# A change to a kernel

A Trainium2 kernel in Tile. Each change is traced through the code before it is run; then its result is given, and at the end why.

## The inputs

From the reference program:

~~~python
kernel_name = 'mk_cond_resid_d2_seqx_r2_135c8f'
~~~

The reference program's inputs, by name, type and shape:

~~~text
x: float32 [64, 128, 2048]
itok_B_0_15: int32 [64]
itok_B_78_3631: int32 [64]
L0_cond_weights: float32 [16, 128, 128]
L1_cond_log_dt: float32 [128]
L1_cond_C: float32 [128, 64, 2]
L1_cond_log_A_real: float32 [128, 64]
L1_cond_A_imag: float32 [128, 64]
L1_cond_D: float32 [128]
~~~

## The kernel

This version passes the check below.

~~~python
import math
from contextlib import ExitStack
import numpy as np
import concourse.bass as bass
import concourse.tile as tile
from concourse import mybir
from concourse._compat import with_exitstack
from concourse.masks import make_identity
F32 = mybir.dt.float32
I32 = mybir.dt.int32
AF = mybir.ActivationFunctionType
ALU = mybir.AluOpType
PSUM = bass.MemoryType.PSUM
DRAM = bass.MemoryType.DRAM
P = 128
MAGIC = 12582912.0
MAGIC12 = 3072.0
TWO_PI = 6.283185
INV_2PI = 1.0 / (2.0 * math.pi)
INV_2PI_HI = round(INV_2PI * 2**14) / 2**14
INV_2PI_LO = INV_2PI - INV_2PI_HI
LN2_HI = round(math.log(2.0) * 2**14) / 2**14
LN2_LO = math.log(2.0) - LN2_HI
LOG2E = 1.0 / math.log(2.0)
DRE, FHI, FLO, PHI = range(4)
AMP, NAMPX, LR, LI = range(4)
NPAR = 4
Q = 128
SEGS = (1024, 1024)
TP = 4
ATAN = [
    c / (4 * math.pi)
    for c in (
        0.9999993329,
        -0.3332985605,
        0.1994653599,
        -0.1390853351,
        0.0964200441,
        -0.0559098861,
        0.0218612288,
        -0.0040540580,
    )
]
def _weave(*chains):
    chains = list(chains)
    while chains:
        for chain in list(chains):
            if chain in chains and next(chain, chain) is chain:
                chains = [c for c in chains if c is not chain]
            yield
def _exp(V, out, x, k, ki):
    V.tensor_scalar(x, x, -87.0, 88.0, ALU.max, ALU.min)
    yield
    V.tensor_scalar(k, x, LOG2E, MAGIC, ALU.mult, ALU.add)
    yield
    V.tensor_scalar(k, k, MAGIC, None, ALU.subtract)
    yield
    V.scalar_tensor_tensor(x, k, -LN2_HI, x, ALU.mult, ALU.add)
    yield
    V.scalar_tensor_tensor(x, k, -LN2_LO, x, ALU.mult, ALU.add)
    yield
    V.tensor_scalar(out, x, 1.0 / math.factorial(8), None, ALU.mult)
    yield
    V.tensor_scalar(ki, k, 127.0, float(2**23), ALU.add, ALU.mult)
    for d in range(7, 0, -1):
        V.scalar_tensor_tensor(out, out, 1.0 / math.factorial(d), x, ALU.add, ALU.mult)
        yield
    V.scalar_tensor_tensor(out, out, 1.0, ki.bitcast(F32), ALU.add, ALU.mult)
    yield
class _Parameters:
    def __init__(self, nc, pool, psp, wk, ident, log_dt, c_in, log_a_real, a_imag):
        self.nc, self.V, self.psp, self.wk, self.ident = nc, nc.vector, psp, wk, ident
        N = self.N = a_imag.shape[1]
        self.pool = pool
        self.logs = self.new("logs", N + 1)
        nc.scalar.dma_start(self.logs[:, 0:1], log_dt.rearrange("(h o) -> h o", o=1))
        nc.scalar.dma_start(self.logs[:, 1 : N + 1], log_a_real)
        self.aim = self.new("aim")
        nc.scalar.dma_start(self.aim, a_imag)
        self.cc = pool.tile([P, N, 2], F32, tag="cc", name="cc")
        nc.scalar.dma_start(self.cc, c_in)
        self.exps = self.new("exps", N + 1)
        self.dre, self.dim = self.new("dre"), self.new("dim")
        self.fhi, self.flo = self.new("fhi"), self.new("flo")
        self.turns = pool.tile([P, 2, 2, N], F32, tag="turns", name="turns")
        self.trig = pool.tile([P, 2, 2, N], F32, tag="trig", name="trig")
        self.half = self.new("half")
        self.em, self.mag, self.den = self.new("em"), self.new("mag"), self.new("den")
        self.ar, self.ai = self.new("ar"), self.new("ai")
        self.gr, self.gi = self.new("gr"), self.new("gi")
        self.phi = pool.tile([P, 2, N], F32, tag="phi", name="phi")
        self.turn1 = pool.tile([P, 2, N], F32, tag="turn1", name="turn1")
    def new(self, name, n=None, dtype=F32):
        return self.pool.tile([P, n or self.N], dtype, tag=name, name=name)
    def rates(self):
        N, V = self.N, self.V
        yield from _exp(V, self.exps, self.logs, self.new("xl_k", N + 1), self.new("xl_ki", N + 1, I32))
        dt = self.exps[:, 0:1]
        V.tensor_scalar(self.dim, self.aim, dt, None, ALU.mult)
        yield
        V.tensor_scalar(self.dre, self.exps[:, 1 : N + 1], dt, -1.0, ALU.mult, ALU.mult)
        yield
    def frequencies(self):
        V, dim, fhi, flo, turns = self.V, self.dim, self.fhi, self.flo, self.turns
        hi, lo = self.new("hi"), self.new("lo")
        tk = self.pool.tile([P, 2, self.N], F32, tag="tk", name="tk")
        V.tensor_scalar(lo, dim, 4097.0, None, ALU.mult)
        yield
        V.tensor_scalar(fhi, dim, INV_2PI, MAGIC12, ALU.mult, ALU.add)
        V.tensor_tensor(hi, lo, dim, ALU.subtract)
        yield
        V.tensor_scalar(fhi, fhi, MAGIC12, None, ALU.subtract)
        V.tensor_tensor(hi, lo, hi, ALU.subtract)
        yield
        V.tensor_scalar(turns[:, 0, 0, :], fhi, 1.0, None, ALU.mult)
        V.tensor_scalar(turns[:, 0, 1, :], fhi, float(Q), None, ALU.mult)
        V.tensor_tensor(lo, dim, hi, ALU.subtract)
        yield
        V.scalar_tensor_tensor(flo, hi, INV_2PI_HI, fhi, ALU.mult, ALU.subtract)
        V.tensor_scalar(tk, turns[:, 0], MAGIC, MAGIC, ALU.add, ALU.subtract)
        yield
        V.scalar_tensor_tensor(flo, lo, INV_2PI_HI, flo, ALU.mult, ALU.add)
        V.tensor_tensor(turns[:, 0], turns[:, 0], tk, ALU.subtract)
        yield
        V.scalar_tensor_tensor(flo, dim, INV_2PI_LO, flo, ALU.mult, ALU.add)
        yield
        for i, steps in enumerate((1.0, float(Q))):
            V.scalar_tensor_tensor(turns[:, 0, i, :], flo, steps, turns[:, 0, i, :], ALU.mult, ALU.add)
        yield
        V.tensor_scalar(tk, turns[:, 0], MAGIC, MAGIC, ALU.add, ALU.subtract)
        yield
        V.tensor_tensor(turns[:, 0], turns[:, 0], tk, ALU.subtract)
        yield
        V.tensor_scalar(turns[:, 1], turns[:, 0], 0.25, None, ALU.add)
        yield
        V.tensor_scalar(tk, turns[:, 1], MAGIC, MAGIC, ALU.add, ALU.subtract)
        yield
        V.tensor_tensor(turns[:, 1], turns[:, 1], tk, ALU.subtract)
        yield
    def sines(self):
        self.nc.scalar.activation(self.trig, self.turns, AF.Sin, scale=TWO_PI)
        self.nc.scalar.activation(self.half, self.turns[:, 0, 0, :], AF.Sin, scale=TWO_PI / 2)
    def decays(self):
        V, x, em = self.V, self.new("x"), self.em
        V.tensor_scalar(x, self.dre, -32.0, 1.0 / 64, ALU.max, ALU.mult)
        yield
        V.tensor_scalar(em, x, 1.0 / math.factorial(9), None, ALU.mult)
        yield
        for d in range(8, 0, -1):
            V.scalar_tensor_tensor(em, em, 1.0 / math.factorial(d), x, ALU.add, ALU.mult)
            yield
        for _ in range(6):
            V.scalar_tensor_tensor(em, em, 2.0, em, ALU.add, ALU.mult)
            yield
    def inverse(self):
        V, are, aim = self.V, self.exps[:, 1 : self.N + 1], self.aim
        big, tmp, ar, ai, den = self.new("big"), self.new("tmp0"), self.ar, self.ai, self.den
        V.scalar_tensor_tensor(big, aim, -1.0, aim, ALU.mult, ALU.max)
        yield
        V.tensor_tensor(big, big, are, ALU.max)
        yield
        V.reciprocal(big, big)
        yield
        V.scalar_tensor_tensor(ar, are, -1.0, big, ALU.mult, ALU.mult)
        V.tensor_tensor(ai, aim, big, ALU.mult)
        yield
        V.tensor_tensor(den, ar, ar, ALU.mult)
        V.tensor_tensor(tmp, ai, ai, ALU.mult)
        yield
        V.tensor_tensor(den, den, tmp, ALU.add)
        yield
        V.reciprocal(den, den)
        yield
        V.tensor_tensor(den, den, big, ALU.mult)
        yield
    def decay_of_chunk(self):
        arg = self.new("arg")
        self.V.tensor_scalar(arg, self.dre, float(Q), None, ALU.mult)
        yield
        yield from _exp(self.V, self.mag, arg, self.new("xm_k"), self.new("xm_ki", None, I32))
    def gains(self):
        V, trig, half, em = self.V, self.trig, self.half, self.em
        zr, zi, nr, ni = self.new("zr"), self.new("zi"), self.new("nr"), self.new("ni")
        t1, t2, gr, gi = self.new("t1"), self.new("t2"), self.gr, self.gi
        V.tensor_tensor(half, half, half, ALU.mult)
        V.tensor_tensor(zr, em, trig[:, 1, 0, :], ALU.mult)
        V.scalar_tensor_tensor(zi, em, 1.0, trig[:, 0, 0, :], ALU.add, ALU.mult)
        V.scalar_tensor_tensor(zr, half, -2.0, zr, ALU.mult, ALU.add)
        cr, ci = self.cc[:, :, 0], self.cc[:, :, 1]
        V.tensor_tensor(t1, ci, zi, ALU.mult)
        V.tensor_tensor(ni, cr, zi, ALU.mult)
        V.tensor_tensor(nr, cr, zr, ALU.mult)
        V.tensor_tensor(t2, ci, zr, ALU.mult)
        V.tensor_tensor(nr, nr, t1, ALU.subtract)
        V.tensor_tensor(ni, ni, t2, ALU.add)
        V.tensor_tensor(gr, nr, self.ar, ALU.mult)
        V.tensor_tensor(t2, nr, self.ai, ALU.mult)
        V.tensor_tensor(t1, ni, self.ai, ALU.mult)
        V.tensor_tensor(gi, ni, self.ar, ALU.mult)
        V.tensor_tensor(gr, gr, t1, ALU.add)
        V.tensor_tensor(gi, gi, t2, ALU.subtract)
        V.tensor_tensor(gr, gr, self.den, ALU.mult)
        V.tensor_tensor(gi, gi, self.den, ALU.mult)
        yield
    def phases(self):
        V, gr, gi, phi = self.V, self.gr, self.gi, self.phi[:, 0, :]
        a, b, z, zz = self.new("a"), self.new("b"), self.new("z"), self.new("zz")
        sw, neg = self.new("sw"), self.new("neg")
        V.scalar_tensor_tensor(a, gr, -1.0, gr, ALU.mult, ALU.max)
        V.scalar_tensor_tensor(b, gi, -1.0, gi, ALU.mult, ALU.max)
        yield
        V.tensor_tensor(z, a, b, ALU.max)
        V.tensor_tensor(sw, b, a, ALU.is_gt)
        yield
        V.tensor_scalar(z, z, 1e-30, None, ALU.max)
        V.tensor_tensor(a, a, b, ALU.min)
        yield
        V.reciprocal(z, z)
        yield
        V.tensor_tensor(z, z, a, ALU.mult)
        yield
        V.tensor_tensor(zz, z, z, ALU.mult)
        V.tensor_scalar(neg, gr, 0.0, None, ALU.is_lt)
        yield
        V.tensor_scalar(phi, zz, ATAN[7], None, ALU.mult)
        yield
        for d in range(6, 0, -1):
            V.scalar_tensor_tensor(phi, phi, ATAN[d], zz, ALU.add, ALU.mult)
            yield
        V.scalar_tensor_tensor(phi, phi, ATAN[0], z, ALU.add, ALU.mult)
        yield
        for mirror, at in ((sw, 0.125), (neg, 0.25)):
            V.tensor_scalar(a, phi, -2.0, at, ALU.mult, ALU.add)
            yield
            V.tensor_tensor(a, a, mirror, ALU.mult)
            yield
            V.tensor_tensor(phi, phi, a, ALU.add)
            yield
        V.tensor_scalar(a, gi, 0.0, -2.0, ALU.is_lt, ALU.mult)
        yield
        V.scalar_tensor_tensor(phi, a, 1.0, phi, ALU.add, ALU.mult)
        yield
        V.tensor_scalar(self.phi[:, 1, :], phi, 0.25, None, ALU.add)
        yield
    def phase_sines(self):
        self.nc.scalar.activation(self.turn1, self.phi, AF.Sin, scale=TWO_PI)
    def sizes(self):
        V, gr, gi = self.V, self.gr, self.gi
        sin, cos = self.turn1[:, 0, :], self.turn1[:, 1, :]
        self.wr, self.wi = self.new("wr"), self.new("wi")
        p, q, self.amp = self.new("p"), self.new("q"), self.new("amp")
        V.tensor_tensor(p, sin, sin, ALU.mult)
        V.tensor_tensor(q, sin, cos, ALU.mult)
        yield
        V.tensor_scalar(p, p, -4.0, 2.0, ALU.mult, ALU.add)
        V.scalar_tensor_tensor(q, q, 4.0, gi, ALU.mult, ALU.mult)
        yield
        V.tensor_tensor(p, p, gr, ALU.mult)
        yield
        V.tensor_tensor(self.amp, p, q, ALU.add)
        yield
        V.tensor_tensor(self.wr, self.amp, cos, ALU.mult)
        V.scalar_tensor_tensor(self.wi, self.amp, -1.0, sin, ALU.mult, ALU.mult)
        yield
    def steps_of_chunk(self):
        self.lr, self.li = self.new("lr"), self.new("li")
        self.V.tensor_tensor(self.lr, self.mag, self.trig[:, 1, 1, :], ALU.mult)
        self.V.tensor_tensor(self.li, self.mag, self.trig[:, 0, 1, :], ALU.mult)
        yield
    def spread(self, name, *rows):
        N, V = self.N, self.V
        out = self.pool.tile([P, 4, 2, N], F32, tag=name, name=name)
        for i, (src, scale) in enumerate(rows):
            V.tensor_scalar(out[:, i], src.unsqueeze(1).to_broadcast([P, 2, N]), scale, None, ALU.mult)
        return out
    def lay(self, name, rows, n, to, swapped=None):
        ps = self.psp.tile([P, 4, P], F32, tag="tr", name=name, bufs=2)
        for k in range(n):
            self.nc.tensor.transpose(ps[:, k, :], rows[:, k].rearrange("p a n -> p (a n)"), self.ident)
        for f in range(2):
            lanes = slice(f * self.N, (f + 1) * self.N)
            got = ps[lanes, 0:n, :].rearrange("p k (j f d) -> p f k j d", f=2, d=2)
            self.V.tensor_copy(to(lanes, f, n), got[:, f])
            if swapped is not None:
                self.V.tensor_copy(to(lanes, f, n)[:, swapped], got[:, 1 - f, swapped])
    def row(self, table, r0):
        return lambda lanes, f, n: table[lanes, r0 : r0 + n, :].rearrange("p k (j d) -> p k j d", d=2)
    def weight(self, lanes, f, n):
        return self.wk[lanes, 0:n, :, f].rearrange("p k (j d) -> p k j d", d=2)
@with_exitstack
def cond_resid_ssm_kernel(
    ctx: ExitStack,
    tc: tile.TileContext,
    x: bass.AP,
    cond: bass.AP,
    length: bass.AP,
    weights: bass.AP,
    log_dt: bass.AP,
    c_in: bass.AP,
    log_a_real: bass.AP,
    a_imag: bass.AP,
    d_in: bass.AP,
    out: bass.AP,
):
    nc = tc.nc
    ctx.enter_context(tc.manual_schedule())
    B, C, L = x.shape
    S = weights.shape[0]
    N = a_imag.shape[1]
    NS = len(SEGS)
    SL = SEGS[0]
    HL = SL // 2
    KK = HL // Q
    NQ = 2 * KK
    BK = 512
    NP = C // 2
    GP = 8 // KK
    NG = NP // GP
    CG = 2 * GP
    NT = NP // TP
    NE = Q + 1
    KP = 2 * Q
    assert sum(SEGS) == L and set(SEGS) == {SL} and KK == 4
    assert C == P == Q and B == P // 2 and N == P // 2 and TP * Q == BK
    I8 = mybir.dt.uint8
    const = ctx.enter_context(tc.tile_pool(name="const", bufs=1))
    tab = ctx.enter_context(tc.tile_pool(name="tab", bufs=1))
    big = ctx.enter_context(tc.tile_pool(name="big", bufs=10))
    s0 = ctx.enter_context(tc.tile_pool(name="s0", bufs=4))
    dram = ctx.enter_context(tc.tile_pool(name="dram", bufs=1, space=DRAM))
    psp = ctx.enter_context(tc.tile_pool(name="psp", bufs=1, space=PSUM))
    scr = [dram.tile([P, C, HL], F32, tag=f"scr{s}", name=f"scr{s}") for s in range(NS)]
    kpad = dram.tile([C, KP], F32, tag="kpad", name="kpad")
    btd = dram.tile([NG, P, GP * 4 * N], F32, tag="btd", name="btd")
    carry = dram.tile([NP, P, 2, B], F32, tag="carry", name="carry")
    ci = const.tile([1, B], I32, tag="ci", name="ci")
    wres = const.tile([P, S, C], F32, tag="wres", name="wres")
    ident = const.tile([P, P], F32, tag="ident", name="ident")
    ptab = const.tile([P, NPAR, NP], F32, tag="ptab", name="ptab")
    mask = const.tile([P, NS, HL], I8, tag="mask", name="mask")
    xbs, w1s = {}, {}
    BT = 2
    QB = SL // BK
    AHEAD = 9
    WAHEAD = 3
    def fetch(s, n):
        xbs[s, n] = big.tile([P, BT, SL], F32, tag="x", name=f"xb_{s}_{n}")
        src = x[n * BT : (n + 1) * BT, :, s * SL : (s + 1) * SL]
        nc.sync.dma_start(xbs[s, n], src.rearrange("b c t -> c b t"))
    def weigh(s, b):
        w1s[s, b] = s0.tile([P, C], F32, tag="w1", name=f"w1_{s}_{b}")
        at = nc.values_load(
            ci[:, b : b + 1],
            engines=(mybir.EngineType.Pool,),
            min_val=0,
            max_val=S - 1,
            skip_runtime_bounds_check_because="it is clamped above",
        )
        nc.gpsimd.tensor_copy(w1s[s, b], wres[:, bass.ds(at, 1), :].rearrange("p s d -> p (s d)"))
    def project(s, b, q, ps, n_banks=1):
        n, r = divmod(b, BT)
        own = xbs[s, n][:, r, :]
        for k in range(n_banks):
            cols = slice((q + k) * BK, (q + k + 1) * BK)
            nc.tensor.matmul(ps[:, k], w1s[s, b], own[:, cols], start=True, stop=True)
        cols = slice(q * BK, (q + n_banks) * BK)
        nc.scalar.copy(own[:, cols], ps.rearrange("p k t -> p (k t)"))
        if q + n_banks == QB:
            to = scr[s].rearrange("(f b) c t -> b c f t", f=2)[b]
            nc.scalar.dma_start(to, own.rearrange("c (f t) -> c f t", f=2))
            del w1s[s, b]
            if r == BT - 1:
                del xbs[s, n]
    def batch0(b):
        if b % BT == 0 and b // BT + AHEAD < B // BT:
            fetch(0, b // BT + AHEAD)
        if b + WAHEAD < B:
            weigh(0, b + WAHEAD)
        project(0, b, 0, psp.tile([P, QB, BK], F32, tag="y", name=f"p0_0_{b}", bufs=2), QB)
    V = nc.vector
    es = [tab.tile([P, TP, 2, NE], F32, tag=f"e{g}", name=f"e_{g}") for g in range(NT)]
    def par_of(row, g, i):
        return gtab[:, row, g * TP + i : g * TP + i + 1]
    def exps(g):
        for i in range(TP):
            nc.scalar.activation(es[g][:, i, 0, :], steps, AF.Exp, scale=par_of(DRE, g, i))
    early = tc.tile_pool(name="early", bufs=1)
    earlies = early.__enter__()
    gtab = earlies.tile([P, NPAR, NP], F32, tag="gtab", name="gtab")
    wk = earlies.tile([P, 2, NP, 2], F32, tag="wk", name="wk")
    drow = earlies.tile([2, NP], F32, tag="drow", name="drow")
    quarter = earlies.tile([P, 1], F32, tag="quarter", name="quarter")
    steps = earlies.tile([P, NE], F32, tag="steps", name="steps")
    with tc.tile_pool(name="setup", bufs=1) as setup:
        craw = setup.tile([1, B], I32, tag="craw", name="craw")
        nc.scalar.dma_start(craw, cond.rearrange("(o b) -> o b", o=1))
        nc.sync.dma_start(wres, weights.rearrange("s c d -> c s d"))
        par = _Parameters(nc, setup, psp, wk, ident, log_dt, c_in, log_a_real, a_imag)
        make_identity(nc, ident)
        for n in range(AHEAD):
            fetch(0, n)
        cf = setup.tile([1, B], F32, tag="cf", name="cf")
        ck = setup.tile([1, B], F32, tag="ck", name="ck")
        V.memset(quarter, math.pi / 2)
        V.memset(wk, 0.0)
        zero = setup.tile([P, Q], F32, tag="zero", name="zero")
        V.memset(zero, 0.0)
        V.tensor_copy(cf, craw)
        V.tensor_scalar(ck, cf, 0.0, float(S), ALU.is_lt, ALU.mult)
        V.tensor_tensor(cf, cf, ck, ALU.add)
        V.tensor_scalar(cf, cf, 0.0, float(S - 1), ALU.max, ALU.min)
        V.tensor_copy(ci, cf)
        V.tensor_tensor(wres, wres, ident.unsqueeze(1).to_broadcast([P, S, C]), ALU.add)
        for b in range(WAHEAD):
            weigh(0, b)
        li = setup.tile([P, 1], I32, tag="li", name="li")
        with nc.allow_non_contiguous_dma(reason="128 gains and 64 lengths"):
            nc.scalar.dma_start(
                drow.rearrange("c (j d) -> c j d", d=2), d_in.rearrange("(j c d) -> c j d", c=2, d=2)
            )
            for f in range(2):
                nc.scalar.dma_start(li[f * B : (f + 1) * B, :], length.rearrange("(b o) -> b o", o=1))
        nc.scalar.dma_start(kpad[:, Q:KP], zero)
        stepi = setup.tile([P, NE], I32, tag="stepi", name="stepi")
        ti = setup.tile([P, HL], I32, tag="ti", name="ti")
        nc.gpsimd.iota(stepi, [[-1, NE]], base=Q, channel_multiplier=0)
        nc.gpsimd.iota(ti, [[1, HL]], base=0, channel_multiplier=0)
        def run(chain, n=None):
            for _ in chain if n is None else zip(range(n), chain):
                pass
        lf = setup.tile([P, 1], F32, tag="lf", name="lf")
        tf = setup.tile([P, HL], F32, tag="tf", name="tf")
        def masks():
            V.tensor_scalar(drow, drow, 1.0, None, ALU.add)
            V.tensor_copy(lf, li)
            V.tensor_copy(steps, stepi)
            yield
            V.tensor_copy(tf, ti)
            yield
            V.tensor_scalar(tf[B:P], tf[B:P], float(HL), None, ALU.add)
            yield
            for s in range(NS):
                if s:
                    V.tensor_scalar(tf, tf, float(SL), None, ALU.add)
                    yield
                V.tensor_scalar(mask[:, s, :], tf, lf, None, ALU.is_lt)
                yield
        run(par.rates())
        freq = par.frequencies()
        others = _weave(par.decays(), par.decay_of_chunk(), par.inverse())
        run(_weave(freq, others), 32)
        run(freq)
        rows = par.spread("rows1", (par.dre, 1.0), (par.fhi, 1.0), (par.flo, 1.0))
        run(others, 12)
        for b in range(3):
            batch0(b)
        par.sines()
        run(others)
        batch0(3)
        par.lay("ppar_1", rows, 3, par.row(gtab, DRE))
        run(par.gains())
        phases = _weave(par.phases(), masks(), par.steps_of_chunk())
        for b in range(4, 10):
            batch0(b)
            run(phases, 12)
            if b >= 6:
                exps(b - 6)
        run(phases)
        rows = par.spread("rows2", (par.phi[:, 0, :], 1.0))
        par.phase_sines()
        par.lay("ppar_2", rows, 1, par.row(gtab, PHI))
        run(par.sizes())
        batch0(10)
        rows = par.spread("rows3", (par.amp, 1.0), (par.amp, -1.0), (par.lr, 1.0), (par.li, 1.0))
        batch0(11)
        par.lay("ppar_3", rows, 4, par.row(ptab, AMP), swapped=1)
        rows = par.spread("rows4", (par.wr, 1.0), (par.wi, 1.0))
        par.lay("ppar_4", rows, 2, par.weight)
    ts, ks = {}, {}
    tmp = tc.tile_pool(name="tmp", bufs=1)
    tmps = tmp.__enter__()
    def angles(g):
        t = ts[g] = tmps.tile([P, 2, TP, NE], F32, tag="t", name=f"t_{g}", bufs=4)
        a, r = t[:, 0], t[:, 1]
        for i in range(TP):
            V.tensor_scalar(a[:, i, :], steps, par_of(FHI, g, i), None, ALU.mult)
            yield
        V.tensor_scalar(r, a, MAGIC, MAGIC, ALU.add, ALU.subtract)
        yield
        V.tensor_tensor(a, a, r, ALU.subtract)
        yield
        for i in range(TP):
            V.tensor_scalar(r[:, i, :], steps, par_of(FLO, g, i), par_of(PHI, g, i), ALU.mult, ALU.add)
            yield
        V.tensor_tensor(a, a, r, ALU.add)
        yield
        V.tensor_scalar(r, a, MAGIC, MAGIC, ALU.add, ALU.subtract)
        yield
        V.tensor_tensor(a, a, r, ALU.subtract)
        yield
        V.scalar_tensor_tensor(r, a, -1.0, a, ALU.mult, ALU.max)
        later(2, sines, g)
        if g % 4 == 3 and g + 1 < NT:
            for k in range(4):
                later(2 + (k + 1) // 2, exps, g + 1 + k)
        yield
    def sines(g):
        nc.scalar.activation(ts[g][:, 0], ts[g][:, 0], AF.Sin, scale=TWO_PI)
        nc.scalar.activation(ts[g][:, 1], ts[g][:, 1], AF.Sin, bias=quarter, scale=-TWO_PI)
    def products(g):
        V.tensor_tensor(es[g][:, :, 1, :], ts[g][:, 0], es[g][:, :, 0, :], ALU.mult)
        yield
        V.tensor_tensor(es[g][:, :, 0, :], ts[g][:, 1], es[g][:, :, 0, :], ALU.mult)
        del ts[g]
        for lag, step in ((3, lags), (4, keep_lags), (6, gain_lags), (8, store_lags)):
            later(lag, step, g)
        yield
    def lags(g):
        pk = ks[g] = psp.tile([2, TP, Q], F32, tag="tr", name=f"pk_{g}", bufs=2)
        for i in range(TP):
            for part in range(2):
                w = wk[:, part, g * TP + i, :]
                nc.tensor.matmul(pk[:, i, :], w, es[g][:, i, part, 1:NE], start=(part == 0), stop=(part == 1))
    def keep_lags(g):
        krow = tmps.tile([2, TP, Q], F32, tag="krow", name=f"krow_{g}", bufs=3)
        nc.scalar.copy(krow, ks[g])
        ks[g] = krow
    def gain_lags(g):
        last = ks[g][:, :, Q - 1]
        V.tensor_tensor(last, last, drow[:, g * TP : (g + 1) * TP], ALU.add)
    def store_lags(g):
        h0 = 2 * g * TP
        nc.gpsimd.dma_start(kpad[h0 : h0 + 2 * TP, 0:Q].rearrange("(p c) q -> c p q", c=2), ks.pop(g))
    SPAN = 28
    pieces = [(s, b, q) for s in range(1, NS) for b in range(B) for q in range(QB)]
    FILL = 12
    begun = told = done = 0
    def due(i):
        return min(len(pieces), FILL + (len(pieces) - FILL) * (i + 1) // SPAN)
    def some(n):
        nonlocal done
        for s, b, q in pieces[done : done + n]:
            weights_for(done + WAHEAD * QB + 1)
            project(s, b, q, psp.tile([P, 1, BK], F32, tag="tr", name=f"p0_{s}_{b}_{q}", bufs=2))
            done += 1
    def fetches(n):
        nonlocal begun
        while begun < min(n + BT * QB, len(pieces)):
            fetch(pieces[begun][0], pieces[begun][1] // BT)
            begun += BT * QB
    def weights_for(n):
        nonlocal told
        while told < min(n, len(pieces)):
            weigh(*pieces[told][:2])
            told += QB
    plan = {}
    def later(lag, step, g):
        plan.setdefault(now + lag, []).append((step, g))
    def tables():
        for g in range(NT + 2):
            if g < NT:
                yield from angles(g)
            elif g > NT:
                yield from [None] * 12
            if g >= 2:
                yield from products(g - 2)
    making = tables()
    for now in range(12, B + 9):
        if now < B:
            batch0(now)
        for step, g in plan.pop(now, ()):
            step(g)
        for _ in range(6):
            next(making, None)
        if now == 60:
            fetches(FILL)
    assert not plan and next(making, None) is None
    tmp.__exit__(None, None, None)
    early.__exit__(None, None, None)
    s1 = ctx.enter_context(tc.tile_pool(name="s1", bufs=2))
    xs, us, ss, bts, tts, ys = {}, {}, {}, {}, {}, {}
    half = [slice(0, B), slice(B, P)]
    NI = NS * NG
    def seg(i):
        return divmod(i, NG)
    def load(i):
        s, g = seg(i)
        xs[i] = big.tile([P, CG, HL], F32, tag="x", name=f"x_{i}")
        nc.sync.dma_start(xs[i], scr[s][:, g * CG : (g + 1) * CG, :])
    def toeplitz(i):
        s, g = seg(i)
        tts[i] = s1.tile([P, CG, Q], F32, tag="tt", name=f"tt_{i}")
        row = kpad[g * CG : (g + 1) * CG, :]
        nc.gpsimd.dma_start(tts[i], bass.AP(row.tensor, row.offset, [[1, P], [KP, CG], [1, Q]]))
    def input_weights(i):
        s, g = seg(i)
        bts[i] = s1.tile([P, GP, 4, N], F32, tag="bt", name=f"bt_{i}")
        if s > 0:
            nc.sync.dma_start(bts[i].rearrange("p d k m -> p (d k m)"), btd[g])
            return
        pb = psp.tile([P, GP, 4, N], F32, tag="tr", name=f"pb_{i}", bufs=2)
        for d in range(GP):
            pair = g * GP + d
            for part in range(2):
                to = pb[:, d, part : 4 - part : 3 - 2 * part, :]
                nc.tensor.transpose(to, es[pair // TP][:, pair % TP, part, 1:NE], ident)
        nc.scalar.copy(bts[i], pb)
    def keep_weights(i):
        s, g = seg(i)
        if s == 0 and NS > 1:
            nc.sync.dma_start(btd[g], bts[i].rearrange("p d k m -> p (d k m)"))
    def channel(n):
        return n % 2 * 2 + n // 2
    def turn(i, n):
        c = channel(n)
        u = s1.tile([P, KK, P], F32, tag="u", name=f"u_{i}_{n}", bufs=CG + 2)
        tr = psp.tile([P, KK, P], F32, tag="tr", name=f"tr_{i}_{n}", bufs=2)
        for k in range(KK):
            nc.tensor.transpose(tr[:, k, :], xs[i][:, c, k * Q : (k + 1) * Q], ident)
        nc.scalar.copy(u, tr)
        us[i, n] = u
    def states(i):
        s, g = seg(i)
        ss[i] = s1.tile([P, GP, 3, KK + 1, 2, B], F32, tag="s", name=f"s_{i}", bufs=2)
        first = ss[i][:, :, :, 0, 0, :]
        if s == 0:
            nc.gpsimd.memset(first, 0.0)
        else:
            for d in range(GP):
                nc.gpsimd.dma_start(first[:, d, 0:2], carry[g * GP + d])
    def inputs(i, n):
        s, g = seg(i)
        d, c = divmod(n, 2)
        nv = BK - B if s == NS - 1 else BK
        v = psp.tile([P, BK], F32, tag="v", name=f"v_{i}_{n}", bufs=2)
        w = bts[i][:, d, 2 * c : 2 * c + 2, :].rearrange("p k m -> p (k m)")
        nc.tensor.matmul(v[:, 0:nv], w, us[i, n].rearrange("p k r -> p (k r)")[:, 0:nv], start=True, stop=True)
        for part, row in ((0, AMP), (1, NAMPX)):
            lanes = half[c ^ part]
            own = ss[i][half[c], d, part, 1:, :, :].rearrange("p k f b -> p (k f b)")
            amp = ptab[lanes, row, g * GP + d : g * GP + d + 1]
            nc.scalar.activation(own[:, 0:nv], v[lanes, 0:nv], AF.Copy, scale=amp)
    def scan(i, lo, hi):
        s, g = seg(i)
        st = ss[i]
        def times(row, new, src, own, d):
            pair = g * GP + d
            factor = ptab[:, row, pair : pair + 1]
            nc.vector.scalar_tensor_tensor(new[:, d, 0:2], src, factor, own[:, d, 0:2], ALU.mult, ALU.add)
        for m in range(max(lo, 1 if s == 0 else 0), min(hi, NQ if s < NS - 1 else NQ - 1)):
            f, k = divmod(m, KK)
            old, own = st[:, :, :, k, f, :], st[:, :, :, k + 1, f, :]
            new = st[:, :, :, 0, 1, :] if m == KK - 1 else own
            for d in range(GP):
                times(LR, new, old[:, d, 0:2], own, d)
                if d == 0:
                    nc.vector.tensor_scalar(old[:, :, 2], old[:, :, 0], -1.0, None, ALU.mult)
            for d in range(GP):
                times(LI, new, old[:, d, 1:3], new, d)
    def carry_on(i):
        s, g = seg(i)
        if s < NS - 1:
            for d in range(GP):
                nc.gpsimd.dma_start(carry[g * GP + d], ss[i][:, d, 0:2, KK, 1, :])
    def inside(i, n):
        if n % 2 == 0:
            ys[i, n // 2] = psp.tile([P, 2, KK, Q], F32, tag="y", name=f"y_{i}_{n}", bufs=2)
        y = ys[i, n // 2][:, n % 2]
        u = us.pop((i, n))
        for k in range(KK):
            nc.tensor.matmul(
                y[:, k, :], u[:, k, :], tts[i][:, n, :], start=(k == 0), stop=False, skip_group_check=True
            )
    def outputs(i, d):
        s, g = seg(i)
        pair = g * GP + d
        st = ss[i]
        e = es[pair // TP]
        for k in range(KK):
            for part in range(2):
                for c in range(2):
                    nc.tensor.matmul(
                        ys[i, d][:, c, k, :],
                        st[half[c], d, part, k, :, :].rearrange("p f b -> p (f b)"),
                        e[half[c], pair % TP, part, 0:Q],
                        start=False,
                        stop=(part == 1),
                        skip_group_check=True,
                    )
        keep_k = mask[:, s, :].rearrange("r (k t) -> r k t", k=KK)
        nc.vector.copy_predicated(
            xs[i][:, d::2, :].rearrange("r c (k t) -> r c k t", k=KK),
            keep_k.unsqueeze(1).to_broadcast([P, 2, KK, Q]),
            ys.pop((i, d))[:, :, :, ::-1],
        )
    def store(i):
        s, g = seg(i)
        for f in range(2):
            t0 = s * SL + f * HL
            nc.sync.dma_start(out[:, g * CG : (g + 1) * CG, t0 : t0 + HL], xs[i][half[f]])
        del xs[i]
    def iteration(i):
        nxt = i + 1 < NI
        if i + 2 < NI and seg(i + 2)[0] > 0:
            input_weights(i + 2)
        if i + 3 < NI:
            load(i + 3)
        fetches(due(i + 1))
        if nxt:
            toeplitz(i + 1)
            if seg(i + 1)[0] == 0:
                input_weights(i + 1)
            states(i + 1)
        quota = due(i) - done
        for n in range(CG):
            if nxt:
                turn(i + 1, n)
            if nxt and n > 0:
                inputs(i + 1, n - 1)
            if i >= 0:
                inside(i, n)
            some(quota * (n + 1) // CG - quota * n // CG)
        if i > 0:
            store(i - 1)
        if i >= 0:
            carry_on(i)
        if nxt:
            inputs(i + 1, CG - 1)
            keep_weights(i + 1)
            scan(i + 1, 0, 2 if seg(i + 1)[0] == 0 else 1)
        for d in range(GP):
            if i >= 0:
                outputs(i, d)
            if nxt and d == 0:
                scan(i + 1, 2, 3) if seg(i + 1)[0] == 0 else scan(i + 1, 1, 2)
        if nxt:
            scan(i + 1, 3 if seg(i + 1)[0] == 0 else 2, NQ)
    load(0)
    load(1)
    some(8)
    for i in range(-1, NI):
        iteration(i)
    store(NI - 1)
_INS = [
    "x",
    "itok_B_0_15",
    "itok_B_78_3631",
    "L0_cond_weights",
    "L1_cond_log_dt",
    "L1_cond_C",
    "L1_cond_log_A_real",
    "L1_cond_A_imag",
    "L1_cond_D",
]
def kernel(**inputs):
    import concourse.bacc as bacc
    from concourse.bass_utils import run_bass_kernel_spmd
    nc = bacc.Bacc("TRN2", target_bir_lowering=False, num_devices=1)
    arrays, args = {}, []
    for name in _INS:
        a = np.ascontiguousarray(inputs[name])
        arrays[f"in_{name}_dram"] = a
        args.append(nc.dram_tensor(f"in_{name}_dram", a.shape, mybir.dt.from_np(a.dtype), kind="ExternalInput").ap())
    shape = arrays["in_x_dram"].shape
    args.append(nc.dram_tensor("out_0_dram", shape, F32, kind="ExternalOutput").ap())
    with tile.TileContext(nc) as tc:
        cond_resid_ssm_kernel(tc, *args)
    r = run_bass_kernel_spmd(nc, [arrays], core_ids=[0])
    return r.results[0]["out_0_dram"]
~~~

## The check

Each version is built for the chip and then run in the instruction-level simulator with its race detector on. The run must end, and the outputs must be finite and agree with the reference within bounds. A version can fail by a data race, a semaphore race, a deadlock, NaN or inf, wrong values, a read of memory that it has not written, or a refusal by the build. The simulator fills memory that was never written with NaN and refuses most reads of bytes that still belong to an earlier tile. Tile gives a tile its slot at its first write; tiles of one tag take their slots in the order in which the code first writes them, while other ready work may be reordered; a deadlock over slots is found when the kernel is built.

## Change 1, to the kernel above

~~~diff
--- before.py
+++ after.py
@@ -320,6 +320,8 @@
     NT = NP // TP
     NE = Q + 1
     KP = 2 * Q
+    NR = 32
+    NL = 25
     assert sum(SEGS) == L and set(SEGS) == {SL} and KK == 4
     assert C == P == Q and B == P // 2 and N == P // 2 and TP * Q == BK
     I8 = mybir.dt.uint8
@@ -331,6 +333,7 @@
     psp = ctx.enter_context(tc.tile_pool(name="psp", bufs=1, space=PSUM))
     scr = [dram.tile([P, C, HL], F32, tag=f"scr{s}", name=f"scr{s}") for s in range(NS)]
     kpad = dram.tile([C, KP], F32, tag="kpad", name="kpad")
+    dbyrow = dram.tile([C], F32, tag="dbyrow", name="dbyrow")
     btd = dram.tile([NG, P, GP * 4 * N], F32, tag="btd", name="btd")
     carry = dram.tile([NP, P, 2, B], F32, tag="carry", name="carry")
     ci = const.tile([1, B], I32, tag="ci", name="ci")
@@ -388,7 +391,9 @@
     earlies = early.__enter__()
     gtab = earlies.tile([P, NPAR, NP], F32, tag="gtab", name="gtab")
     wk = earlies.tile([P, 2, NP, 2], F32, tag="wk", name="wk")
-    drow = earlies.tile([2, NP], F32, tag="drow", name="drow")
+    dcol = earlies.tile([P, NT // 4], F32, tag="dcol", name="dcol")
+    some_l = earlies.tile([P, NL], F32, tag="some_l", name="some_l")
+    pick = earlies.tile([P, TP, Q], F32, tag="pick", name="pick")
     quarter = earlies.tile([P, 1], F32, tag="quarter", name="quarter")
     steps = earlies.tile([P, NE], F32, tag="steps", name="steps")
     with tc.tile_pool(name="setup", bufs=1) as setup:
@@ -413,26 +418,49 @@
         V.tensor_tensor(wres, wres, ident.unsqueeze(1).to_broadcast([P, S, C]), ALU.add)
         for b in range(WAHEAD):
             weigh(0, b)
-        li = setup.tile([P, 1], I32, tag="li", name="li")
+        lens = setup.tile([P, 1], I32, tag="lens", name="lens")
         with nc.allow_non_contiguous_dma(reason="128 gains and 64 lengths"):
-            nc.scalar.dma_start(
-                drow.rearrange("c (j d) -> c j d", d=2), d_in.rearrange("(j c d) -> c j d", c=2, d=2)
-            )
+            by_row, by_channel = dbyrow.rearrange("(j d c) -> c j d", d=2, c=2), d_in.rearrange("(j c d) -> c j d", c=2, d=2)
+            for c in range(2):
+                nc.gpsimd.dma_start(by_row[c], by_channel[c])
+            for i in range(TP):
+                nc.gpsimd.dma_start(dcol[i * NR : (i + 1) * NR, :], dbyrow.rearrange("(h r) -> r h", r=NR))
             for f in range(2):
-                nc.scalar.dma_start(li[f * B : (f + 1) * B, :], length.rearrange("(b o) -> b o", o=1))
+                nc.scalar.dma_start(lens[f * B : (f + 1) * B, :], length.rearrange("(b o) -> b o", o=1))
         nc.scalar.dma_start(kpad[:, Q:KP], zero)
         stepi = setup.tile([P, NE], I32, tag="stepi", name="stepi")
         ti = setup.tile([P, HL], I32, tag="ti", name="ti")
         nc.gpsimd.iota(stepi, [[-1, NE]], base=Q, channel_multiplier=0)
         nc.gpsimd.iota(ti, [[1, HL]], base=0, channel_multiplier=0)
+        lint = setup.tile([P, NL], I32, tag="lint", name="lint")
+        by16 = setup.tile([P, TP, 8, 16], I32, tag="by16", name="by16")
+        by1 = setup.tile([P, TP, 8, 16], I32, tag="by1", name="by1")
+        lane = setup.tile([P, 1], I32, tag="lane", name="lane")
+        lanef = setup.tile([P, 1], F32, tag="lanef", name="lanef")
+        nc.gpsimd.iota(lint[:, 0:8], [[16, 8]], base=0, channel_multiplier=0)
+        nc.gpsimd.iota(lint[:, 8:24], [[1, 16]], base=0, channel_multiplier=0)
+        nc.gpsimd.iota(lint[:, 24:25], [[0, 1]], base=Q, channel_multiplier=0)
+        nc.gpsimd.iota(lane, [[0, 1]], base=0, channel_multiplier=1)
+        nc.gpsimd.iota(by16, [[NR, TP], [-1, 8], [0, 16]], base=7, channel_multiplier=0)
+        nc.gpsimd.iota(by1, [[NR, TP], [0, 8], [-1, 16]], base=8 + 15, channel_multiplier=0)
         def run(chain, n=None):
             for _ in chain if n is None else zip(range(n), chain):
                 pass
         lf = setup.tile([P, 1], F32, tag="lf", name="lf")
         tf = setup.tile([P, HL], F32, tag="tf", name="tf")
         def masks():
-            V.tensor_scalar(drow, drow, 1.0, None, ALU.add)
-            V.tensor_copy(lf, li)
+            V.tensor_scalar(dcol, dcol, 1.0, None, ALU.add)
+            V.tensor_copy(some_l, lint)
+            V.tensor_copy(lanef, lane)
+            yield
+            picked = pick.rearrange("p i q -> p (i q)")
+            V.tensor_scalar(picked, by16.rearrange("p i a b -> p (i a b)"), lanef, None, ALU.is_equal)
+            yield
+            V.scalar_tensor_tensor(
+                picked, by1.rearrange("p i a b -> p (i a b)"), lanef, picked, ALU.is_equal, ALU.add
+            )
+            yield
+            V.tensor_copy(lf, lens)
             V.tensor_copy(steps, stepi)
             yield
             V.tensor_copy(tf, ti)
@@ -479,58 +507,77 @@
     ts, ks = {}, {}
     tmp = tc.tile_pool(name="tmp", bufs=1)
     tmps = tmp.__enter__()
+    parts = tmps.tile([P, NP, NR], F32, tag="parts", name="parts")
+    whole = tmps.tile([P, NP, NL], F32, tag="whole", name="whole")
+    last = tmps.tile([P, NP, 1], F32, tag="last", name="last")
+    def partial_angles(k):
+        own = parts[:, :, 0:NL]
+        by_l = some_l.unsqueeze(1).to_broadcast([P, NP, NL])
+        def of(row, n):
+            return gtab[:, row, :].unsqueeze(2).to_broadcast([P, NP, n])
+        if k == 0:
+            nc.gpsimd.memset(parts, 0.0)
+            V.tensor_tensor(own, of(FHI, NL), by_l, ALU.mult)
+            V.tensor_scalar(whole, own, MAGIC, MAGIC, ALU.add, ALU.subtract)
+        elif k == 1:
+            V.tensor_tensor(own, own, whole, ALU.subtract)
+            V.tensor_tensor(whole, of(FLO, NL), by_l, ALU.mult)
+        else:
+            V.tensor_tensor(own, own, whole, ALU.add)
+            V.tensor_tensor(parts[:, :, 0:8], parts[:, :, 0:8], of(PHI, 8), ALU.add)
+            V.tensor_tensor(parts[:, :, 24:25], parts[:, :, 24:25], of(PHI, 1), ALU.add)
+            V.tensor_scalar(last, parts[:, :, 24:25], MAGIC, MAGIC, ALU.add, ALU.subtract)
+            V.tensor_tensor(last, parts[:, :, 24:25], last, ALU.subtract)
+    def turn_parts(g):
+        ps[g] = psp.tile([P, P], F32, tag="tr", name=f"pa_{g}", bufs=2)
+        nc.tensor.transpose(ps[g], parts[:, g * TP : (g + 1) * TP, :].rearrange("p i r -> p (i r)"), ident)
+    def keep_parts(g):
+        a = tmps.tile([P, P], F32, tag="a", name=f"a_{g}", bufs=2)
+        nc.scalar.copy(a, ps[g])
+        ps[g] = a
+    def add_parts(g):
+        a = ps[g]
+        ps[g] = psp.tile([P, TP, Q], F32, tag="v", name=f"pt_{g}", bufs=2)
+        nc.tensor.matmul(
+            ps[g].rearrange("p i q -> p (i q)"), a, pick.rearrange("p i q -> p (i q)"), start=True, stop=True
+        )
     def angles(g):
-        t = ts[g] = tmps.tile([P, 2, TP, NE], F32, tag="t", name=f"t_{g}", bufs=4)
+        t = ts[g] = tmps.tile([P, 2, TP, NE], F32, tag="t", name=f"t_{g}", bufs=3)
         a, r = t[:, 0], t[:, 1]
-        for i in range(TP):
-            V.tensor_scalar(a[:, i, :], steps, par_of(FHI, g, i), None, ALU.mult)
-            yield
-        V.tensor_scalar(r, a, MAGIC, MAGIC, ALU.add, ALU.subtract)
-        yield
-        V.tensor_tensor(a, a, r, ALU.subtract)
-        yield
-        for i in range(TP):
-            V.tensor_scalar(r[:, i, :], steps, par_of(FLO, g, i), par_of(PHI, g, i), ALU.mult, ALU.add)
-            yield
-        V.tensor_tensor(a, a, r, ALU.add)
-        yield
-        V.tensor_scalar(r, a, MAGIC, MAGIC, ALU.add, ALU.subtract)
-        yield
-        V.tensor_tensor(a, a, r, ALU.subtract)
-        yield
-        V.scalar_tensor_tensor(r, a, -1.0, a, ALU.mult, ALU.max)
-        later(2, sines, g)
-        if g % 4 == 3 and g + 1 < NT:
-            for k in range(4):
-                later(2 + (k + 1) // 2, exps, g + 1 + k)
-        yield
+        V.tensor_scalar(r[:, :, 1:NE], ps[g], MAGIC, MAGIC, ALU.add, ALU.subtract)
+        V.tensor_tensor(a[:, :, 1:NE], ps.pop(g), r[:, :, 1:NE], ALU.subtract)
+        V.tensor_copy(a[:, :, 0:1], last[:, g * TP : (g + 1) * TP, :])
+        V.tensor_scalar(r.bitcast(I32), a.bitcast(I32), 0x7FFFFFFF, None, ALU.bitwise_and)
     def sines(g):
         nc.scalar.activation(ts[g][:, 0], ts[g][:, 0], AF.Sin, scale=TWO_PI)
         nc.scalar.activation(ts[g][:, 1], ts[g][:, 1], AF.Sin, bias=quarter, scale=-TWO_PI)
     def products(g):
         V.tensor_tensor(es[g][:, :, 1, :], ts[g][:, 0], es[g][:, :, 0, :], ALU.mult)
-        yield
         V.tensor_tensor(es[g][:, :, 0, :], ts[g][:, 1], es[g][:, :, 0, :], ALU.mult)
         del ts[g]
-        for lag, step in ((3, lags), (4, keep_lags), (6, gain_lags), (8, store_lags)):
-            later(lag, step, g)
-        yield
     def lags(g):
-        pk = ks[g] = psp.tile([2, TP, Q], F32, tag="tr", name=f"pk_{g}", bufs=2)
-        for i in range(TP):
-            for part in range(2):
-                w = wk[:, part, g * TP + i, :]
-                nc.tensor.matmul(pk[:, i, :], w, es[g][:, i, part, 1:NE], start=(part == 0), stop=(part == 1))
+        pk = ks[g] = psp.tile([P, Q], F32, tag="tr", name=f"pk_{g}", bufs=2)
+        pairs = slice(g // 4 * 16, g // 4 * 16 + 16)
+        for part in range(2):
+            for i in range(TP):
+                w = wk[:, part, pairs, :].rearrange("p k c -> p (k c)")
+                nc.tensor.matmul(
+                    pk[i * NR : (i + 1) * NR, :], w, es[g][:, i, part, 1:NE], start=(part == 0), stop=(part == 1)
+                )
     def keep_lags(g):
-        krow = tmps.tile([2, TP, Q], F32, tag="krow", name=f"krow_{g}", bufs=3)
+        krow = tmps.tile([P, Q], F32, tag="krow", name=f"krow_{g}", bufs=3)
         nc.scalar.copy(krow, ks[g])
         ks[g] = krow
     def gain_lags(g):
-        last = ks[g][:, :, Q - 1]
-        V.tensor_tensor(last, last, drow[:, g * TP : (g + 1) * TP], ALU.add)
+        at = ks[g][:, Q - 1 : Q]
+        V.tensor_tensor(at, at, dcol[:, g // 4 : g // 4 + 1], ALU.add)
     def store_lags(g):
         h0 = 2 * g * TP
-        nc.gpsimd.dma_start(kpad[h0 : h0 + 2 * TP, 0:Q].rearrange("(p c) q -> c p q", c=2), ks.pop(g))
+        to = kpad[h0 : h0 + 2 * TP, 0:Q].rearrange("(i c) q -> c i q", c=2)
+        krow = ks.pop(g)
+        for c in range(2):
+            r0 = g % 4 * 8 + c
+            nc.gpsimd.dma_start(to[c], krow[r0 : r0 + 3 * 34 + 1 : 34, :])
     SPAN = 28
     pieces = [(s, b, q) for s in range(1, NS) for b in range(B) for q in range(QB)]
     FILL = 12
@@ -553,28 +600,34 @@
         while told < min(n, len(pieces)):
             weigh(*pieces[told][:2])
             told += QB
-    plan = {}
-    def later(lag, step, g):
-        plan.setdefault(now + lag, []).append((step, g))
-    def tables():
-        for g in range(NT + 2):
-            if g < NT:
-                yield from angles(g)
-            elif g > NT:
-                yield from [None] * 12
-            if g >= 2:
-                yield from products(g - 2)
-    making = tables()
-    for now in range(12, B + 9):
-        if now < B:
-            batch0(now)
-        for step, g in plan.pop(now, ()):
-            step(g)
-        for _ in range(6):
-            next(making, None)
+    ps = {}
+    FIRST = 15
+    STEPS = {
+        12: store_lags,
+        10: gain_lags,
+        8: keep_lags,
+        7: lags,
+        6: products,
+        4: sines,
+        3: angles,
+        2: add_parts,
+        1: keep_parts,
+        0: turn_parts,
+    }
+    for now in range(12, B):
+        batch0(now)
+        if now < FIRST:
+            partial_angles(now - 12)
+        if now < 18:
+            exps(2 * now - 20)
+            exps(2 * now - 19)
+        for lag, step in STEPS.items():
+            g, odd = divmod(now - FIRST - lag, 2)
+            if not odd and 0 <= g < NT:
+                step(g)
         if now == 60:
             fetches(FILL)
-    assert not plan and next(making, None) is None
+    assert not ps and not ts and not ks
     tmp.__exit__(None, None, None)
     early.__exit__(None, None, None)
     s1 = ctx.enter_context(tc.tile_pool(name="s1", bufs=2))
@@ -693,12 +746,12 @@
             keep_k.unsqueeze(1).to_broadcast([P, 2, KK, Q]),
             ys.pop((i, d))[:, :, :, ::-1],
         )
-    def store(i):
-        s, g = seg(i)
-        for f in range(2):
+    def store(i, d=None):
+        s, g = seg(i)
+        own = slice(0, CG) if d is None else slice(d, CG, 2)
+        for f, queue in ((0, nc.sync), (1, nc.sync if d is None else nc.scalar)):
             t0 = s * SL + f * HL
-            nc.sync.dma_start(out[:, g * CG : (g + 1) * CG, t0 : t0 + HL], xs[i][half[f]])
-        del xs[i]
+            queue.dma_start(out[:, g * CG : (g + 1) * CG, t0 : t0 + HL][:, own], xs[i][half[f], own])
     def iteration(i):
         nxt = i + 1 < NI
         if i + 2 < NI and seg(i + 2)[0] > 0:
@@ -731,6 +784,8 @@
         for d in range(GP):
             if i >= 0:
                 outputs(i, d)
+            if not nxt:
+                store(i, d)
             if nxt and d == 0:
                 scan(i + 1, 2, 3) if seg(i + 1)[0] == 0 else scan(i + 1, 1, 2)
         if nxt:
@@ -740,7 +795,6 @@
     some(8)
     for i in range(-1, NI):
         iteration(i)
-    store(NI - 1)
 _INS = [
     "x",
     "itok_B_0_15",
~~~

### Trace

1. The diff in order.
   - New constants are NR=32 and NL=25, plus a 1-D DRAM tile `dbyrow` [C].
   - `drow` is replaced by `dcol` [128,4], `some_l` [128,25] and `pick` [128,4,128].
   - `li` becomes `lens`. The gains go through `dbyrow` to `dcol` on the gpsimd queue.
   - Six iotas fill `lint`, `lane`, `by16` and `by1`, and `masks` gains three steps before `steps`.
   - `tmps` gains `parts`, `whole`, `last` and `a` (2 bufs). `t` drops to 3 bufs and `krow` becomes [128,128].
   - Angles are now made by a transpose (tag `tr`) and a matmul (tag `v`).
   - `lags` writes [128,128] by four 32-row column slices. `store_lags` uses partition step 34.
   - `plan`/`later` is replaced by `STEPS`, and all remaining exps run at now 12 to 17.
   - The last `store` is split by `d` over two queues, and `del xs[i]` is gone.

2. Gains. Who writes `dbyrow` before `dcol` reads it? `by_row[c]` is [32,2] for c=0,1, and `by_channel[c]` has the same shape. Together they fill all 128 elements, with row 4j+2d+c taking channel 4j+2c+d. Pair 2j+d therefore owns rows 2·pair+c, the row order that `kpad` uses. The Trainium skill's DMA page says two DMAs on one queue are not ordered, so the completion wait matters. `dbyrow` is a Tile-tracked tile, like `btd` and `carry`, and the generated semaphore orders the read. `dcol[i*32+r, h]` becomes `dbyrow[32h+r]`. The four slices 0:32 to 96:128 cover every partition. The one-element runs are inside `allow_non_contiguous_dma`.

3. Does `steps` exist before `exps(0)` at b=6? `run(phases, 12)` makes 12 advances over three chains, so b=4 gives four rounds. `masks` yields after `dcol/some_l/lanef`, after the first `picked`, after the second, then after `lf, steps`. The fourth round writes `steps` during b=4. `run(phases)` exhausts the remainder, so both halves of `mask` are still made. `lint` 0:8, 8:24 and 24:25 covers all 25 columns.

4. `pick`. `by16` at (i,a,b) is 32i+7−a, and `by1` is 32i+23−b. Column q=16a+b selects rows 7−a and 23−b of block i. Those rows of `some_l` hold 16(7−a) and 15−b, and their sum is 127−q. `steps[1+q]` is Q−1−q=127−q, which agrees at q=0 (127), q=17 (110) and q=127 (0). Row 24 holds 128, matching column 0 of the old angle. PHI is added only in rows 0 to 7 and row 24, so each sum gets it once. Rows 25 to 31 are zero from the memset, and no NaN meets a zero weight. The operands are int32 against an fp32 pointer scalar, with values below 2^24, so equality is exact.

5. `partial_angles`. At now=12 `parts` is zeroed, `own`=FHI·l, and `whole` is its rounding. At 13 `own−whole` is taken and `whole` is overwritten with FLO·l. At 14 it is added, PHI is added, and `last` is reduced to half a turn. FHI is a multiple of about 2^-11, so FHI·l with l≤128 keeps the old accuracy. `turn_parts` first reads at 15, after all of this in program order. `gtab` rows 0 to 3 were laid by ppar_1 and ppar_2.

6. The pipeline for g=0: turn at 15, keep 16, add 17, angles 18, sines 19, products 21, lags 22, keep 23, gain 25, store 27. For g=15, turn is at 45 and store at 57, below 64, so the final assert sees empty dicts. A middle trip, g=7: turn at 29, store at 41.

7. Can slots deadlock? On even offsets, `keep_lags` empties its pk before `turn_parts` writes a new pa. On odd offsets, `lags` writes pk, then `keep_parts` empties pa. At most two `tr` tiles are live, against 2 bufs. `v` is written at lag 2 and read at lag 3, so one is live. `t` lives from lag 3 to lag 6 with a new one every 2, so at most two of 3 slots are held. `krow` lives from 8 to 12, so three slots suffice: at lag 12 the store is issued before a new keep. PSUM is y 4 banks, tr 2, v 2: exactly eight, as each new tile fits one bank.

8. `add_parts`: `a` is [(i r), lane], so `a.T @ pick` gives [lane, (i q)], 512 fp32, one bank. The transpose input is 4·32=128 columns.

9. `angles`: each Vector op has at most one PSUM input. `a[:, :, 1:NE]` and `a[:, :, 0:1]` fill `a` before the bitwise read. Does the immediate reach the ALU as raw bits? The skill page on Vector scalar operands says bit-vector mode passes an immediate as a raw 32-bit pattern. With both operands viewed as I32 the mask clears the sign bit, giving |a| as the old max did. How the builder encodes that integer is not printed.

10. `lags`: w is 16 pairs × 2 = 32 columns, and output partitions 32i start at 0, 32, 64 and 96. Each `start=True` opens a group while others are open in the same bank. The PSUM page of the Trainium skill says the clear covers the bank × the quadrants written, so the four groups are independent. All have K=128, hence one row tile.

11. Which row does pair 4g+i get? k=(g%4)·4+i, so the partition is 32i+2k+c = 34i+8(g%4)+c. The slice `r0 : r0+103 : 34` gives exactly those four. For g=15, c=1, r0=25: 25, 59, 93, 127, in range. `to[c]` is [4,128]. The step is in dim 0 of a DMA, so the compute-engine one-row rule does not apply. `gain_lags` adds `dcol[:, g//4]`, row 32(g//4)+r, which is the same pair's gain, at lag 0.

12. Exps at 12 to 17 give g=4 to 15, and g=0 to 3 ran in setup. Products for g=0 come at 21, later than all. Each `es` has its own slot.

13. Space: `tmps` is 8192+6400+256+1024+12384+1536=29792 bytes. With about 5 KB of `early`, this stays under the 51200 bytes that `s1` later takes in the same region.

14. Final store: at i=31, d=0 stores channels 0,2 and d=1 stores 1,3, each after its `copy_predicated`. `store(30)` precedes it. The missing `del` keeps only a Python reference; `tts` and `ss` are never deleted either.

15. Weighing: no fault was followed to a failure. The riskiest access is the strided read of `krow`, closed by 34i+8(g%4)+c matching the matmul rows. What remains open is builder acceptance of the 1-D DRAM tile and of the integer mask. The forecast is a pass.

Verdict before the run: it passes the check (chance of passing: 77 in 100).

### Result

The version passed the check. It also gave the right result on a Trainium2 chip.

## Why change 1 passed

A near version deadlocked:

~~~text
DeadlockException: Deadlock detected!
Tile li_410 (needed by I-412, InstTensorTensor from kernel.py::268) is waiting for a slot of tag 'li' (without tag= or offset=, a tile's tag is its name) of pool 'setup' (bufs=1); all of that tag's slots are held by li_190.
Tile p0_0_9_508 (needed by I-509, InstMatmult from kernel.py::368) is waiting for a slot of tag 'y' of pool 'psp' (bufs=2); all of that tag's slots are held by p0_0_7_478, p0_0_8_494.
Tile w1_0_13_539 (needed by I-543, InstTensorCopy from kernel.py::362) is waiting for a slot of tag 'w1' of pool 's0' (bufs=4); all of that tag's slots are held by w1_0_10_473, w1_0_11_489, w1_0_12_503, w1_0_9_448.
[cut]
~~~

From that version to this one:

~~~diff
--- before.py
+++ after.py
@@ -419,13 +419,13 @@
         for b in range(WAHEAD):
             weigh(0, b)
-        li = setup.tile([P, 1], I32, tag="li", name="li")
+        lens = setup.tile([P, 1], I32, tag="lens", name="lens")
         with nc.allow_non_contiguous_dma(reason="128 gains and 64 lengths"):
-            nc.gpsimd.dma_start(
-                dbyrow.rearrange("(j d c) -> j d c", d=2, c=2), d_in.rearrange("(j c d) -> j d c", c=2, d=2)
-            )
+            by_row, by_channel = dbyrow.rearrange("(j d c) -> c j d", d=2, c=2), d_in.rearrange("(j c d) -> c j d", c=2, d=2)
+            for c in range(2):
+                nc.gpsimd.dma_start(by_row[c], by_channel[c])
             for i in range(TP):
                 nc.gpsimd.dma_start(dcol[i * NR : (i + 1) * NR, :], dbyrow.rearrange("(h r) -> r h", r=NR))
             for f in range(2):
-                nc.scalar.dma_start(li[f * B : (f + 1) * B, :], length.rearrange("(b o) -> b o", o=1))
+                nc.scalar.dma_start(lens[f * B : (f + 1) * B, :], length.rearrange("(b o) -> b o", o=1))
         nc.scalar.dma_start(kpad[:, Q:KP], zero)
         stepi = setup.tile([P, NE], I32, tag="stepi", name="stepi")
@@ -461,5 +461,5 @@
             )
             yield
-            V.tensor_copy(lf, li)
+            V.tensor_copy(lf, lens)
             V.tensor_copy(steps, stepi)
             yield
~~~

The easiest place to break was the slot of tag `li` in pool `setup`, which has `bufs=1`. `_Parameters` gets `setup` as its pool, so `self.li = self.new("li")` in `steps_of_chunk` claims that tag.

`_weave(par.phases(), masks(), par.steps_of_chunk())` advances each chain once in round 1, so `steps_of_chunk` writes its `li` there. Change 1 moves the length copy from the first step of `masks` to the fourth. In the near version the lengths are also a tile of tag `li`, so its only slot stays held until a copy written after the second tile's first write.

The message says this: `li_410`, needed by an InstTensorTensor, waits for a slot held by `li_190`. The instruction is likely `self.V.tensor_tensor(self.li, ...)`. The waits for `y` and `w1` slots are likely what stalls behind it.

The passing version names the tile `tag="lens"`, and `V.tensor_copy(lf, lens)` can come late. The kernel before the change had the same shared tag. It was protected because `V.tensor_copy(lf, li)` stood in the first step of `masks`, ahead of `steps_of_chunk` in round 1. The deciding rule, that tiles of one tag share its `bufs` slots, is stated in the message.

The trace in hindsight. The pass was reached without its main risk: step 1 notes "`li` becomes `lens`", and no later step asks which other tile carries tag `li`.

Step 3 is false in "so b=4 gives four rounds": `steps_of_chunk` drops out in round 2, so 12 advances are 3+3+2+2+2, five rounds. `steps` is still written during b=4.

Step 5 is false in "a multiple of about 2^-11": adding 3072 rounds to 2^-12.

Step 14 is false in "at i=31" and "`store(30)`": NI is 2·32=64, so the last trip is i=63, preceded by `store(62)`.

The result settles the doubts of steps 9 and 15 on the integer mask and the 1-D DRAM tile: both were accepted.

To carry over. When a change moves a tile's last read later in woven generators, look for another tile of the same tag in the same pool, including tags formed by helpers such as `self.new("li")`, and, where the tag has `bufs=1`, check that the old tile's last read is still written before the new tile's first write.
